# A change to a kernel

A Trainium2 kernel in raw Bass. Each change is traced through the code before it is run; then its result is given, and at the end why.

## The inputs

From the reference program:

~~~python
kernel_name = 'mk_seq_preln_d4_jaxref_r8_3aa8cc'
~~~

The reference program's inputs, by name, type and shape:

~~~text
L0_attn_x: float32 [2, 1024, 128]
L0_attn_gamma_in: float32 [128]
L0_attn_Wq: float32 [128, 1024]
L0_attn_Wk: float32 [128, 1024]
L0_attn_Wv: float32 [128, 1024]
L0_attn_gnn_w: float32 [2, 64, 64]
L0_attn_gnn_b: float32 [2, 64]
L0_attn_lin_w: float32 [64, 64]
L0_attn_lin_b: float32 [64]
L0_attn_Wo: float32 [1024, 128]
L0_attn_gamma_out: float32 [128]
L0_ffn_W1: float32 [128, 512]
L0_ffn_b1: float32 [512]
L0_ffn_quantum_phases: float32 [512]
L0_ffn_quantum_weights_real: float32 [512]
L0_ffn_quantum_weights_imag: float32 [512]
L0_ffn_W2: float32 [512, 128]
L0_ffn_b2: float32 [128]
L1_attn_w_qkv: float32 [192, 128]
L1_attn_w_out: float32 [128, 64]
L1_attn_b_out: float32 [128]
L1_ffn_Wg: float32 [128, 8]
L1_ffn_bg: float32 [8]
L1_ffn_W1: float32 [8, 128, 128]
L1_ffn_b1: float32 [8, 128]
L1_ffn_W2: float32 [8, 128, 128]
L1_ffn_b2: float32 [8, 128]
L2_attn_wg_w: float32 [128, 128]
L2_attn_wg_b: float32 [128]
L2_attn_wq_w: float32 [128, 128]
L2_attn_wq_b: float32 [128]
L2_attn_wk_w: float32 [128, 128]
L2_attn_wk_b: float32 [128]
L2_attn_wv_w: float32 [128, 128]
L2_attn_wv_b: float32 [128]
L2_attn_out_w: float32 [128, 128]
L2_attn_out_b: float32 [128]
L2_ffn_router_w: float32 [8, 128]
L2_ffn_wg: float32 [8, 128, 512]
L2_ffn_wu: float32 [8, 128, 512]
L2_ffn_wd: float32 [8, 512, 128]
L3_attn_W_in: float32 [128, 512]
L3_attn_conv_w: float32 [256, 4]
L3_attn_conv_b: float32 [256]
L3_attn_W_x: float32 [256, 40]
L3_attn_W_dt: float32 [8, 256]
L3_attn_b_dt: float32 [256]
L3_attn_A_log: float32 [256, 16]
L3_attn_D: float32 [256]
L3_attn_W_out: float32 [256, 128]
L3_ffn_gate_w: float32 [8, 128]
L3_ffn_gate_b: float32 [8]
L3_ffn_expert_bias: float32 [8]
L3_ffn_w1: float32 [8, 128, 512]
L3_ffn_b1: float32 [8, 512]
L3_ffn_w2: float32 [8, 512, 128]
L3_ffn_b2: float32 [8, 128]
~~~

## The kernel

This version passes the check below. Parts that the changes do not touch are left out, as marked.

~~~python
from contextlib import ExitStack
import concourse.bass as bass
from concourse import mybir
ALU = mybir.AluOpType
ACT = mybir.ActivationFunctionType
F32 = mybir.dt.float32
F32R = mybir.dt.float32r
BF16 = mybir.dt.bfloat16
I32 = mybir.dt.int32
AX_X = mybir.AxisListType.X
P = 128
NB = 2
SEQ = 1024
TOK = NB * SEQ
TT = TOK // P
ST = SEQ // P
# ... lines 17 to 32 left out
def ln_stats(dve, step, work, src, tiles, waits=None):
    st, mv, ve = work["stats"], work["mv"], work["ve"]
    for t in range(tiles):
        if waits:
            waits(t)
        step.mark(dve.bn_stats(st[:, t, :], src[:, t, :]))
    dve.wait_ge(step.sem, step.n)
    for t in range(tiles):
        step.mark(dve.bn_aggr(mv[:, t, :], st[:, t, :]))
    dve.wait_ge(step.sem, step.n)
    return dve.tensor_scalar(ve[:, 0:tiles], mv[:, 0:tiles, 1], EPS, None, ALU.add)
def ln_rstd(dve, step, work, tiles):
    ve, sd, y, z = work["ve"], work["sd"], work["rstd"], work["newton"]
    step.then_wait(dve, dve.reciprocal(y[:, 0:tiles], sd[:, 0:tiles]))
    step.then_wait(dve, dve.tensor_tensor(z[:, 0:tiles], y[:, 0:tiles], y[:, 0:tiles], ALU.mult))
    step.then_wait(dve, dve.tensor_tensor(z[:, 0:tiles], z[:, 0:tiles], ve[:, 0:tiles], ALU.mult))
    step.then_wait(dve, dve.tensor_scalar(z[:, 0:tiles], z[:, 0:tiles], -0.5, 1.5, ALU.mult, ALU.add))
    step.then_wait(dve, dve.tensor_tensor(y[:, 0:tiles], y[:, 0:tiles], z[:, 0:tiles], ALU.mult))
def ln_work(sb, name, tiles):
    return {
        "stats": sb(name + "_stats", [P, tiles, 6], F32), "mv": sb(name + "_mv", [P, tiles, 2], F32),
        "ve": sb(name + "_ve", [P, tiles], F32), "sd": sb(name + "_sd", [P, tiles], F32),
        "rstd": sb(name + "_rstd", [P, tiles], F32), "newton": sb(name + "_newton", [P, tiles], F32),
# ... lines 56 to 70 left out
def prenorm(nc, name, x, xnT, ident, rounds=1, gamma=None, xn_keep=None, loads=(), gate=None, ahead=()):
    with ExitStack() as ctx:
# ... lines 73 to 75 left out
        bank = [pb(f"turned{n}", [P, 4, P]) for n in range(4)]
# ... lines 77 to 81 left out
        def _(sp):
            for dst, src in loads:
                sp.dma_start(dst[:], src).then_inc(loaded, 16)
            for weights, arrived in ahead:
                for dst, src in weights:
                    sp.dma_start(dst, src).then_inc(arrived, 16)
        @block.vector
        def _(dve):
            step = Count(step_done)
            src = x
            for r in range(rounds):
                ln_stats(dve, step, work, src, TT).then_inc(ve_ready, 1)
                dve.wait_ge(root_ready, r + 1)
                ln_rstd(dve, step, work, TT)
                for t in range(TT):
                    ins = dve.tensor_scalar(xn[:, t, :], src[:, t, :], work["mv"][:, t, 0:1],
# ... lines 98 to 102 left out
                src = xn
# ... lines 104 to 133 left out
def l0_attention(nc, d, x, xnT, ident, norm):
    with ExitStack() as ctx:
# ... lines 136 to 162 left out
        E = sb("E", [P, 2, 36 * P])
        acc = sb("acc", [P, 2, SEQ - P])
# ... lines 165 to 171 left out
        S = sb("S", [P, ST * 2, DH])
        S2 = sb("S2", [P, ST * 2, DH])
        UT = sb("UT", [P, SEQ])
        FT = sb("FT", [P, SEQ])
        AO = sb("AO", [P, ST * 2, DH])
        OT = sb("OT", [P, PAIRS, SEQ])
# ... lines 178 to 185 left out
        agg = [pb(f"agg{n}", [P, 512]) for n in range(2)]
        turn = pb("turn", [P, 4 * P])
        prod = pb("prod", [P, 4 * P])
        pool_step = sem("pool_step")
# ... lines 190 to 197 left out
        acc_done, s_ready, s_read, small_ready = sem("acc_done"), sem("s_ready"), sem("s_read"), sem("small_ready")
        agg1_ready, ut_kept, uturned, ao_done = sem("agg1_ready"), sem("ut_kept"), sem("uturned"), sem("ao_done")
# ... lines 200 to 205 left out
        dve_step, dve_out, y_ready, y_kept = sem("dve_step"), sem("dve_out"), sem("y_ready"), sem("y_kept")
        ve_ready, root_ready = sem("ve_ready"), sem("root_ready")
        ecol = [sum(SEQ - P * k for k in range(jt)) for jt in range(ST)]
        def e_tile(h, jt, it):
            at = ecol[jt] + (it - jt) * P
            return E[:, h, at:at + P]
        def hi(h):
            return slice(h * DH, (h + 1) * DH)
# ... lines 214 to 216 left out
        through = [sum(1 for p in pieces if p[0] <= jt) for jt in range(ST)]
        NMAX = 12
        def pair(r):
            return ring[r][:, :].rearrange("p (h c) -> p h c", c=512)
# ... lines 221 to 240 left out
        def _(sp):
# ... lines 242 to 247 left out
            for b in range(NB):
# ... lines 249 to 251 left out
                if b < NB - 1:
                    weights(slice(0, P), PAIRS * (b + 1))
        @block.gpsimd
        def _(pool):
            pool.memset(one[:, :], 1.0).then_inc(pool_step, 1)
            pool.memset(cap[:, :], 3.0e38).then_inc(pool_step, 1)
            pool.wait_ge(pool_step, 2)
            pool.affine_select(out=cap[:, :], in_=cap[:, :], compare_op=ALU.is_ge, fill=-1.0e38, base=0,
                               pattern=[[1, P]], channel_multiplier=-1).then_inc(pool_step, 1)
            pool.wait_ge(const_in, NCONST)
            def add_bias(src, row):
                return src, gnnb[row][:, :].unsqueeze(1).broadcast_to([P, 4, P])
            def keep_vb(u):
                for c in range(2):
                    pool.wait_ge(v_kept, u * 2 + (c + 1))
                    t = slice(4 * c, 4 * c + 4)
                    pool.tensor_tensor(VB[:, t, :], *add_bias(VH[:, t, :], 0), ALU.add).then_inc(vb_done, 1)
            def body(g, prev, nb):
                wait(pool, s_ready, g)
                for jt in range(1, ST):
                    pool.wait_ge(exp_done, g * NP + through[jt])
                    w = SEQ - P * jt
                    dst = acc[:, :, SEQ - P - w:SEQ - P]
                    if jt == 1:
                        src = E[:, :, P:SEQ]
                    else:
                        src = dst
                        pool.wait_ge(acc_done, g * 7 + (jt - 1))
                    pool.tensor_tensor(dst, src, E[:, :, ecol[jt]:ecol[jt] + w], ALU.add).then_inc(acc_done, 1)
# ... lines 281 to 289 left out
                for c in range(2):
                    pool.wait_ge(gelu1_done, g * 2 + (c + 1))
                    t = slice(4 * c, 4 * c + 4)
                    pool.tensor_tensor(heads8(G, c), F1[:, t, :].rearrange("p a (h w) -> p (a h) w", w=DH),
                                       spread(small[:, 2, 8 * c:8 * c + 8], [P, 8, DH]), ALU.mult).then_inc(own_done, 1)
                for c in range(2):
                    t = slice(4 * c, 4 * c + 4)
# ... lines 297 to 302 left out
        def _(act):
            def keep_hi(src, dst, ready, kept, scale, u):
                act.wait_ge(ready, u + 1)
                act.activation(dst[:, :], src[:, :], ACT.Copy, scale=scale).then_inc(kept, 1)
# ... lines 307 to 309 left out
            def keep_v(u):
                for c in range(2):
# ... lines 312 to 314 left out
                    t = slice(4 * c, 4 * c + 4)
                    act.activation(VH[:, t, :], v[:, :, 0:P], ACT.Copy).then_inc(v_kept, 1)
                    act.activation(VW[:, t, :], v[:, :, P:2 * P], ACT.Copy).then_inc(vw_kept, 1)
            def keep_mrows(u):
                act.wait_ge(mrow_ready, u * 2 + 1)
                act.activation(top[hi(0), :], ring[0][hi(0), :], ACT.Copy, scale=-1.0).then_inc(top_kept, 1)
# ... lines 321 to 333 left out
            def body(g, prev, nb):
                for k in range(NP):
# ... lines 336 to 341 left out
                    at = ecol[jt] + c0
                    act.activation(E[:, :, at:at + n], pair(k % 2)[:, :, 0:n], ACT.Exp).then_inc(exp_done, 1)
                    if k == 9 and nb is not None:
                        keep_comp(g + 1)
                    if k == 10:
                        act.wait_ge(agg1_ready, g * 2 + 1)
                        act.activation(half(UT, 0), agg[0][:, :], ACT.Copy).then_inc(ut_kept, 1)
# ... lines 349 to 354 left out
                act.activation(half(UT, 1), agg[1][:, :], ACT.Copy).then_inc(ut_kept, 1)
# ... lines 356 to 365 left out
                for c in range(2):
# ... lines 367 to 369 left out
                    act.activation(half(UT, c), agg[c][:, :], ACT.Copy).then_inc(u2_kept, 1)
# ... lines 371 to 380 left out
        def _(pe):
            pe.wait_ge(const_in, NCONST)
            pe.wait_ge(cast_done, 4)
            pe.wait_ge(pool_step, 3)
# ... lines 385 to 387 left out
            def project(dst, part, b, ready):
                for c in range(2):
                    mm = pe.matmul(half(dst, c), wp[:, part * P:(part + 1) * P],
# ... lines 391 to 401 left out
            def row_part(u, it, r, c0, c1):
                for h in range(2):
                    mm = pe.matmul(pair(r)[:, h, 0:c1 - c0], QH[hi(h), it * P:(it + 1) * P], KH[hi(h), c0:c1],
                                   start=True, stop=c1 <= it * P)
                if c1 > it * P:
                    for h in range(2):
                        mm = pe.matmul(pair(r)[:, h, it * P - c0:c1 - c0], identb[:, :], mask[:, :], start=False, stop=True)
                mm.then_inc(rowmax_ready, 1)
            def row_scores(u, *tiles):
                for it in tiles:
# ... lines 412 to 435 left out
            def score(u, k):
# ... lines 437 to 442 left out
                keys = slice(jt * P, (jt + 1) * P)
                at = slice(P * jt + c0, P * jt + c0 + n)
                out = pair(k % 2)
                for a, b in ((KH, QH), (KH, QL), (KL, QH)):
                    for h in range(2):
                        pe.matmul(out[:, h, 0:n], a[hi(h), keys], b[hi(h), at], start=a is KH and b is QH, stop=False,
# ... lines 449 to 451 left out
                for h in range(2):
                    mm = pe.matmul(out[:, h, 0:n], part[hi(h), :], top[hi(h), at], start=False, stop=True,
                                   skip_group_check=True)
                mm.then_inc(score_ready, 1)
            def aggregate(feats, jt, c, last=True):
                lo, hi = max(512 * c, P * jt), 512 * (c + 1)
                at = ecol[jt] - P * jt
                for h in range(2):
                    cols = slice(h * DH, (h + 1) * DH)
                    mm = pe.matmul(agg[c][cols, lo - 512 * c:512], feats[:, jt, cols], E[:, h, at + lo:at + hi],
                                   start=(jt == 0), stop=(jt == 4 * c + 3 and last), skip_group_check=True)
                return mm
            def add_own(g, c):
                pe.wait_ge(own_done, g * 2 + (c + 1))
                for t in range(4):
                    at = 8 * c + 2 * t
                    mm = pe.matmul(agg[c][:, t * P:(t + 1) * P], G[:, at:at + 2, :].rearrange("p a w -> p (a w)"), ident[:, :],
# ... lines 469 to 479 left out
            def row_sums(g, prev, *tiles):
                for it in tiles:
# ... lines 482 to 486 left out
                    else:
                        pe.wait_ge(acc_done, g * 7 + it)
                    for h in range(2):
                        src = e_tile(h, 0, 0) if it == 0 else acc[:, h, (it - 1) * P:it * P]
                        mm = pe.matmul(prod[:, 2 * it + h:2 * it + h + 1], src, one[:, :], start=True, stop=True)
                if it == ST - 1:
                    mm.then_inc(s_ready, 1)
            def turn_u(g, prev, c):
                pe.wait_ge(ut_kept, g * 2 + (c + 1))
# ... lines 496 to 501 left out
                for t in range(4):
                    at = (4 * c + t) * P
                    mm = pe.transpose(turn[:, t * P:(t + 1) * P], UT[:, at:at + P], ident[:, :])
                mm.then_inc(uturned, 1)
            def product(l, c, ready):
                for t in range(4):
                    at = (4 * c + t) * P
                    mm = pe.matmul(prod[:, t * P:(t + 1) * P], UT[:, at:at + P], gnn[l][:, :], start=True, stop=True)
                mm.then_inc(ready, 1)
            def product1(g, c):
                pe.wait_ge(ut_kept, g * 2 + (c + 1))
# ... lines 513 to 630 left out
            def last(b):
                pe.wait_ge(ot_kept, 2 * PAIRS * (b + 1))
                for it in range(ST):
                    if it >= 2:
                        pe.wait_ge(y_kept, ST * b + it - 1)
                    for q in range(PAIRS):
                        mm = pe.matmul(agg[it % 2][:, 0:P], OT[:, q, it * P:(it + 1) * P], wo[:, q, :],
                                       start=(q == 0), stop=(q == PAIRS - 1))
                    mm.then_inc(y_ready, 1)
# ... lines 640 to 643 left out
        def _(dve):
            dve.wait_ge(const_in, NCONST)
            dve.wait_ge(pool_step, 3)
# ... lines 647 to 656 left out
            def row_max(u, *tiles):
                for it in tiles:
                    w = (it + 1) * P
                    if it < 4:
                        dve.wait_ge(rowmax_ready, u * NMAX + (it + 1))
                        dve.tensor_reduce(mx[:, :, it], pair(it % 2)[:, :, 0:w], AX_X, ALU.max).then_inc(max_done, 1)
                    else:
                        n = 4 + 2 * (it - 4)
                        dve.wait_ge(rowmax_ready, u * NMAX + (n + 1))
                        dve.tensor_reduce(mx[:, :, it], pair(0)[:, :, :], AX_X, ALU.max).then_inc(max_done, 1)
                        dve.wait_ge(rowmax_ready, u * NMAX + (n + 2))
                        dve.tensor_reduce(mxb[:, :, it - 4], pair(1)[:, :, 0:w - 512], AX_X, ALU.max).then_inc(max_done, 1)
# ... lines 669 to 671 left out
            def keep_mrow(u):
                dve.wait_ge(mrow_ready, u * 2 + 2)
                dve.tensor_scalar(top[hi(1), :], ring[1][hi(1), :], -1.0, None, ALU.mult).then_inc(mrow_kept, 1)
            def own_score(u, jt):
                k = head_piece[jt]
                dve.wait_ge(score_ready, u * NP + (k + 1))
                block = pair(k % 2)[:, :, 0:P]
# ... lines 679 to 682 left out
                for h in range(2):
                    dve.scalar_tensor_tensor(scrap[:, :], pair(k % 2)[:, h, 0:P], 1.0, ident[:, :], ALU.mult, ALU.mult,
# ... lines 685 to 693 left out
            def sums(g):
                step = Count(dve_step, g * UNIT)
                dve.wait_ge(s_ready, g + 1)
# ... lines 697 to 702 left out
                step.then_wait(dve, dve.reciprocal(small[:, 0:2, :], small[:, 0:2, :]))
                dve.tensor_tensor(small[:, 3, :], small[:, 2, :], small[:, 0, :], ALU.mult).then_inc(small_ready, 1)
            def scaled(dst, g, c, ready, done):
                dve.wait_ge(ready, g * 2 + (c + 1))
                dve.tensor_tensor(heads8(dst, c), as_heads(prod), spread(small[:, 0, 8 * c:8 * c + 8], [P, 8, DH]),
# ... lines 708 to 722 left out
            def keep_out(n, at, c):
                dve.wait_ge(ot_ready, n * 2 - (1 - c))
                flat = OT[:, :, :].rearrange("p a b -> p (a b)")
                if isinstance(at, int):
                    dst = OT[:, at - 1, c * 512:(c + 1) * 512]
                else:
                    dst = flat[:, bass.ds(at * SEQ + (c * 512 - SEQ), 512)]
                dve.tensor_scalar(dst, prod[:, :], linb[:, :], None, ALU.add).then_inc(ot_kept, 1)
# ... lines 731 to 772 left out
            def last(b):
# ... lines 774 to 776 left out
                for it in range(ST):
                    dve.wait_ge(y_ready, ST * b + it + 1)
                    dve.tensor_copy(Y[:, it, :], agg[it % 2][:, 0:P]).then_inc(y_kept, 1)
# ... lines 780 to 804 left out
def l0_ffn(nc, d, x, xnT, ident, norm):
    F = d["f0_w1"].shape[1]
    FC = F // P
    with ExitStack() as ctx:
# ... lines 809 to 823 left out
        hid_ready, angle_kept, turns_kept, y_ready = sem("hid_ready"), sem("angle_kept"), sem("turns_kept"), sem("y_ready")
# ... lines 825 to 837 left out
        def _(act):
# ... lines 839 to 852 left out
            def sine(n):
                act.wait_ge(y_ready, n + 1)
# ... lines 855 to 871 left out
        def _(dve):
# ... lines 873 to 878 left out
            def reduce(n):
# ... lines 880 to 886 left out
                dve.tensor_scalar(s, s, PI_IN, -PI_IN, ALU.min, ALU.max).then_inc(y_ready, 1)
# ... lines 888 to 901 left out
                s = x[:, 4 * g:4 * g + 4, :]
                dve.tensor_tensor(s, outp[g % 2][:, :, :], s, ALU.add).then_inc(out_kept, 1)
            for n in range(1, N):
                reduce(n)
                if n % FC == 2 and n > FC:
                    add(n // FC - 1)
            add(3)
        @block.tensor
        def _(pe):
            pe.wait_ge(w_in, 64)
            def down(g):
                if g >= 2:
                    pe.wait_ge(out_kept, g - 1)
                for c in range(FC):
                    pe.wait_ge(act_ready, FC * g + c + 1)
                    for t in range(4):
                        mm = pe.matmul(outp[g % 2][:, t, :], a[:, g % 2, c, t * P:(t + 1) * P], w2[:, c, :],
                                       start=(c == 0 and t == 0), stop=(c == FC - 1), skip_group_check=True)
                mm.then_inc(out_ready, 1)
            def hidden(n):
                g, c = items[n]
                if n >= HIDS:
                    pe.wait_ge(act_ready, n - HIDS + 1)
                pe.matmul(hid[n % HIDS][:, :], w1[:, c * P:(c + 1) * P], xnT[:, g * 512:(g + 1) * 512],
                          start=True, stop=False, skip_group_check=True).then_inc(hid_ready, 1)
            def add_sine(n):
                g, c = items[n]
                pe.wait_ge(sine_done, n + 1)
                pe.wait_ge(angle_kept, n + 1)
                if n == 0:
                    pe.wait_ge(coef_ready, FC)
                pe.matmul(hid[n % HIDS][:, :], diag[:, c, :], y[:, n % WORKS, :], start=False, stop=True,
                          skip_group_check=True).then_inc(sum_ready, 1)
            for n in range(3):
                hidden(n)
            for n in range(N):
                add_sine(n)
                if n + 3 < N:
                    hidden(n + 3)
                if n % FC == 1 and n > FC:
                    down(n // FC - 1)
            down(3)
def l1_attention(nc, d, x, xnT, ident, norm):
    DI = d["a1_out"].shape[0]
    scale = DI ** -0.5
    with ExitStack() as ctx:
        sb, pb, sem = scope(nc, ctx, "l1a")
        wqkv, wout, bout = sb("wqkv", [P, 3 * DI]), sb("wout", [2 * DI, P]), sb("bout", [P, P])
        maskf = sb("maskf", [P, P])
        w_in = sem("w_in")
        norm([(((wqkv[:, :], d["a1_qkv"]), (maskf[:, :], d["cmask"]), (wout[0:DI, :], d["a1_out"]),
                (wout[DI:2 * DI, :], d["a1_out"]), (bout[:, :], d["a1_bout"].partition_broadcast(P))), w_in)])
        mask, identb = sb("mask", [P, P], BF16), sb("identb", [P, P], BF16)
        identr, part = sb("identr", [P, P], F32R), sb("part", [P, P], F32R)
        one = sb("one", [P, 1])
        QH, KH, QL, KL = (sb(n, [P, SEQ], F32R) for n in ("QH", "KH", "QL", "KL"))
        top = sb("top", [P, SEQ], F32R)
        E = sb("E", [P, 2, 36 * P])
        acc = sb("acc", [P, 2, SEQ - P])
        VH = sb("VH", [P, ST, P])
        UT = sb("UT", [P, SEQ])
        mx, mxb = sb("mx", [P, 2, ST], F32R), sb("mxb", [P, 2, ST // 2], F32R)
        rs = sb("rs", [P, 2, ST])
        ring = [pb(f"ring{n}", [P, SEQ]) for n in range(2)]
        agg = [pb(f"agg{n}", [P, 512]) for n in range(2)]
        vp = [pb(f"vp{n}", [P, 512]) for n in range(2)]
        pool_step, cast_done = sem("pool_step"), sem("cast_done")
        q_ready, k_ready, v_ready, v_kept = sem("q_ready"), sem("k_ready"), sem("v_ready"), sem("v_kept")
        q_hi, k_hi, q_lo, k_lo = sem("q_hi"), sem("k_hi"), sem("q_lo"), sem("k_lo")
        rowmax_ready, max_done, max_all = sem("rowmax_ready"), sem("max_done"), sem("max_all")
        mrow_ready, top_kept, mrow_kept = sem("mrow_ready"), sem("top_kept"), sem("mrow_kept")
        score_ready, exp_done, masked, acc_done = sem("score_ready"), sem("exp_done"), sem("masked"), sem("acc_done")
        agg_ready, ut_kept, s_ready, rs_ready = sem("agg_ready"), sem("ut_kept"), sem("s_ready"), sem("rs_ready")
        y_ready, y_added = sem("y_ready"), sem("y_added")
        ecol = [sum(SEQ - P * k for k in range(jt)) for jt in range(ST)]
        pieces = [(jt, c0) for jt in range(ST) for c0 in range(0, SEQ - P * jt, 512)]
        through = [sum(1 for p in pieces if p[0] <= jt) for jt in range(ST)]
        def hi(b):
            return slice(b * DI, (b + 1) * DI)
        def pair(r):
# ... lines 982 to 987 stand in the diff
            pool.memset(one[:, :], 1.0).then_inc(pool_step, 1)
            pool.wait_ge(w_in, 80)
            pool.wait_ge(k_lo, 1)
            pool.tensor_tensor(x[:, :, :], x[:, :, :], bout[:, :].unsqueeze(1).broadcast_to([P, TT, P]),
                               ALU.add).then_inc(pool_step, 1)
            for jt in range(ST):
                pool.wait_ge(exp_done, through[jt])
                for b in range(2):
# ... lines 996 to 1009 stand in the diff
            act.activation(QH[:, :], ring[0][:, :], ACT.Copy, scale=scale).then_inc(q_hi, 1)
            act.wait_ge(k_ready, 1)
            act.activation(KH[:, :], ring[1][:, :], ACT.Copy).then_inc(k_hi, 1)
            for b in range(2):
                act.wait_ge(v_ready, b + 1)
                act.activation(VH[:, :, hi(b)], vp[b][:, :].rearrange("p (t w) -> p t w", w=DI), ACT.Copy).then_inc(v_kept, 1)
            act.wait_ge(mrow_ready, 1)
            act.activation(top[hi(0), :], ring[0][hi(0), :], ACT.Copy, scale=-1.0).then_inc(top_kept, 1)
            for k, (jt, c0) in enumerate(pieces):
                act.wait_ge(score_ready, k + 1)
                n = min(512, SEQ - P * jt - c0)
                at = ecol[jt] + c0
                act.activation(E[:, :, at:at + n], pair(k % 2)[:, :, 0:n], ACT.Exp).then_inc(exp_done, 1)
                if k == 10:
                    act.wait_ge(agg_ready, 1)
                    act.activation(half(UT, 0), agg[0][:, :], ACT.Copy).then_inc(ut_kept, 1)
            act.wait_ge(agg_ready, 2)
            act.activation(half(UT, 1), agg[1][:, :], ACT.Copy).then_inc(ut_kept, 1)
        @block.tensor
        def _(pe):
            pe.wait_ge(w_in, 80)
            def project(dst, at, ready):
                for c in range(2):
                    for b in range(2):
                        mm = pe.matmul(dst[hi(b), c * 512:(c + 1) * 512], wqkv[:, at:at + DI],
                                       xnT[:, b * SEQ + c * 512:b * SEQ + (c + 1) * 512], start=True, stop=True)
                mm.then_inc(ready, 1)
            def values(b):
                for t in range(ST):
                    mm = pe.matmul(vp[b][:, t * DI:(t + 1) * DI], xnT[:, b * SEQ + t * P:b * SEQ + (t + 1) * P],
                                   wqkv[:, 2 * DI:3 * DI], start=True, stop=True)
                mm.then_inc(v_ready, 1)
            def row_part(it, r, c0, c1):
                for b in range(2):
                    mm = pe.matmul(pair(r)[:, b, 0:c1 - c0], QH[hi(b), it * P:(it + 1) * P], KH[hi(b), c0:c1],
                                   start=True, stop=c1 <= it * P)
                if c1 > it * P:
                    for b in range(2):
                        mm = pe.matmul(pair(r)[:, b, it * P - c0:c1 - c0], identb[:, :], mask[:, :], start=False, stop=True)
                mm.then_inc(rowmax_ready, 1)
            def row_scores(it):
                w = (it + 1) * P
                if it < 4:
                    if it == 0:
                        pe.wait_ge(cast_done, 4)
                        pe.wait_ge(q_lo, 1)
                        pe.wait_ge(k_hi, 1)
                    elif it == 1:
                        pe.wait_ge(k_lo, 1)
                    else:
                        pe.wait_ge(max_done, it - 1)
                    row_part(it, it % 2, 0, w)
                else:
                    for r in range(2):
                        pe.wait_ge(max_done, 3 + r if it == 4 else 4 + 2 * (it - 5) + (r + 1))
                        row_part(it, r, 512 * r, min(w, 512 * (r + 1)))
            def score(k):
                jt, c0 = pieces[k]
                if k == 0:
                    pe.wait_ge(top_kept, 1)
                elif k > 1:
                    pe.wait_ge(exp_done, k - 1)
                n = min(512, SEQ - P * jt - c0)
                keys = slice(jt * P, (jt + 1) * P)
                at = slice(P * jt + c0, P * jt + c0 + n)
                out = pair(k % 2)
                for a, q in ((KH, QH), (KH, QL), (KL, QH)):
                    for b in range(2):
                        pe.matmul(out[:, b, 0:n], a[hi(b), keys], q[hi(b), at], start=a is KH and q is QH, stop=False,
                                  skip_group_check=True)
                if k == 0:
                    pe.wait_ge(mrow_kept, 1)
                for b in range(2):
                    mm = pe.matmul(out[:, b, 0:n], part[hi(b), :], top[hi(b), at], start=False, stop=True,
                                   skip_group_check=True)
                mm.then_inc(score_ready, 1)
            def attend(jt):
                pe.wait_ge(exp_done, through[jt])
                pe.wait_ge(masked, 2 * jt + 2)
                for c in range(2):
                    if c == 0 and jt >= 4:
                        continue
                    lo, end = max(512 * c, P * jt), 512 * (c + 1)
                    at = ecol[jt] - P * jt
                    for b in range(2):
                        mm = pe.matmul(agg[c][hi(b), lo - 512 * c:512], VH[:, jt, hi(b)], E[:, b, at + lo:at + end],
                                       start=(jt == 0), stop=(jt == 4 * c + 3), skip_group_check=True)
                    if jt == 4 * c + 3:
                        mm.then_inc(agg_ready, 1)
            def row_sums(*tiles):
                for it in tiles:
                    if it == 0:
                        pe.wait_ge(pool_step, 1)
                        pe.wait_ge(masked, 2)
                    else:
                        pe.wait_ge(acc_done, it)
# ... lines 1106 to 1113 stand in the diff
            row_scores(0)
            row_scores(1)
            values(1)
            for it in range(2, ST):
                row_scores(it)
            pe.wait_ge(max_all, 1)
            for b in range(2):
                for it in range(ST):
                    mm = pe.matmul(ring[b][:, it * P:(it + 1) * P], mx[:, b, it:it + 1].broadcast_to([P, P]),
                                   identr[:, :], start=True, stop=True)
                mm.then_inc(mrow_ready, 1)
            score(0)
            score(1)
            pe.wait_ge(v_kept, 2)
            for jt in range(ST):
                if jt < ST - 1:
                    for k in range(through[jt], through[jt + 1]):
                        score(k)
                if jt == 5:
# ... lines 1133 to 1148 stand in the diff
            dve.wait_ge(pool_step, 1)
            dve.tensor_copy(mask[:, :], maskf[:, :]).then_inc(cast_done, 1)
            dve.tensor_copy(identb[:, :], ident[:, :]).then_inc(cast_done, 1)
            dve.tensor_copy(identr[:, :], ident[:, :]).then_inc(cast_done, 1)
            dve.tensor_scalar(part[:, :], one[:, 0:1].broadcast_to([P, P]), 1.0 / DI, None, ALU.mult).then_inc(cast_done, 1)
            dve.wait_ge(q_hi, 1)
            dve.scalar_tensor_tensor(QL[:, :], ring[0][:, :], scale, QH[:, :], ALU.mult, ALU.subtract).then_inc(q_lo, 1)
            dve.wait_ge(k_hi, 1)
            dve.tensor_tensor(KL[:, :], ring[1][:, :], KH[:, :], ALU.subtract).then_inc(k_lo, 1)
            for it in range(ST):
                w = (it + 1) * P
                if it < 4:
                    dve.wait_ge(rowmax_ready, it + 1)
                    dve.tensor_reduce(mx[:, :, it], pair(it % 2)[:, :, 0:w], AX_X, ALU.max).then_inc(max_done, 1)
                else:
                    n = 4 + 2 * (it - 4)
                    dve.wait_ge(rowmax_ready, n + 1)
                    dve.tensor_reduce(mx[:, :, it], pair(0)[:, :, :], AX_X, ALU.max).then_inc(max_done, 1)
                    dve.wait_ge(rowmax_ready, n + 2)
                    dve.tensor_reduce(mxb[:, :, it - 4], pair(1)[:, :, 0:w - 512], AX_X, ALU.max).then_inc(max_done, 1)
            dve.wait_ge(max_done, 12)
# ... lines 1170 to 1187 stand in the diff
    step.then_wait(dve, dve.tensor_reduce(best, score, AX_X, ALU.max))
    step.then_wait(dve, dve.tensor_tensor(rank, score, spread(best, shape), ALU.is_ge))
    step.then_wait(dve, dve.tensor_tensor(rank, rank, prio, ALU.mult))
    step.then_wait(dve, dve.tensor_reduce(best, rank, AX_X, ALU.max))
    step.then_wait(dve, dve.tensor_tensor(pick, rank, spread(best, shape), ALU.is_equal))
def gate_top1(nc, name, d, keys, x, ident, pick, norm):
    wkey, bkeys, b2key = keys
    with ExitStack() as ctx:
        sb, pb, sem = scope(nc, ctx, name)
        wg, b2 = sb("wg", [P, NE]), sb("b2", [NE, P])
        bias = [sb(f"bias{n}", [P, NE]) for n in range(len(bkeys))]
        prio = sb("prio", [P, NE])
        score, rank, best = sb("score", [P, TT, NE]), sb("rank", [P, TT, NE]), sb("best", [P, TT])
        pickT = sb("pickT", [NE, TT, P])
        lg = pb("lg", [P, TT, NE])
        loads = [(wg, d[wkey]), (b2, d[b2key]), (prio, d["prio"].partition_broadcast(P))]
        norm(loads + [(t, d[k].partition_broadcast(P)) for t, k in zip(bias, bkeys)], (wg, lg))
        pt = [pb(f"pt{n}", [NE, 4, P]) for n in range(2)]
        bb = [pb(f"bb{n}", [P, 4, P]) for n in range(2)]
        dve_step, pick_ready = sem("dve_step"), sem("pick_ready")
        pt_ready, pt_kept, bb_ready, bb_added = sem("pt_ready"), sem("pt_kept"), sem("bb_ready"), sem("bb_added")
        block = ctx.enter_context(nc.Block(no_gpsimd_drain=True))
        @block.tensor
        def _(pe):
            pe.wait_ge(pick_ready, 1)
            for g in range(4):
                if g >= 2:
                    pe.wait_ge(pt_kept, g - 1)
                for t in range(4):
                    mm = pe.transpose(pt[g % 2][:, t, :], pick[:, 4 * g + t, :], ident[:, :])
                mm.then_inc(pt_ready, 1)
                pe.wait_ge(pt_kept, g + 1)
                if g >= 2:
                    pe.wait_ge(bb_added, g - 1)
                for t in range(4):
                    mm = pe.matmul(bb[g % 2][:, t, :], pickT[:, 4 * g + t, :], b2[:, :], start=True, stop=True)
                mm.then_inc(bb_ready, 1)
        @block.scalar
        def _(act):
            for g in range(4):
                act.wait_ge(pt_ready, g + 1)
                act.activation(pickT[:, 4 * g:4 * g + 4, :], pt[g % 2][:, :, :], ACT.Copy).then_inc(pt_kept, 1)
        @block.vector
        def _(dve):
            step = Count(dve_step)
            shape = [P, TT, NE]
            src = lg
            for t in bias:
                step.then_wait(dve, dve.tensor_tensor(score[:, :, :], src[:, :, :],
                                                      t[:, :].unsqueeze(1).broadcast_to(shape), ALU.add))
                src = score
            first_best(dve, step, pick[:, :, :], score[:, :, :], best[:, :], rank[:, :, :],
                       prio[:, :].unsqueeze(1).broadcast_to(shape), shape)
            dve.engine_nop().then_inc(pick_ready, 1)
            for g in range(4):
                dve.wait_ge(bb_ready, g + 1)
                s = x[:, 4 * g:4 * g + 4, :]
                dve.tensor_tensor(s, bb[g % 2][:, :, :], s, ALU.add).then_inc(bb_added, 1)
def dense_weights(nc, ctx, name, d, keys):
    upkeys, b1key, downkey = keys
    F = d[upkeys[0]].shape[1]
    FC = F // P
    sb, pb, sem = scope(nc, ctx, name + "w")
    up = [[sb(f"up{j}_{u}", [P, F]) for u in range(len(upkeys))] for j in range(2)]
    down = [sb(f"down{j}", [P, FC, P]) for j in range(2)]
    b1 = [sb(f"b1_{j}", [P, FC]) for j in range(2)]
    w_in = [sem("w_in0"), sem("w_in1")]
    ahead = []
    for e in range(2):
        rows = slice(e * P, (e + 1) * P)
        first = [(up[e][u][:, :], d[k][rows, :]) for u, k in enumerate(upkeys)]
        first += [(down[e][:, :, :].rearrange("p a b -> p (a b)"), d[downkey][rows, :])]
        if b1key is not None:
            first += [(b1[e][:, :], d[b1key][rows, :])]
        ahead += [(first, w_in[e])]
    return (up, down, b1, w_in), ahead
def experts_dense(nc, name, kind, d, keys, x, xnT, cw, held):
    upkeys, b1key, downkey = keys
    NU = len(upkeys)
    F = d[upkeys[0]].shape[1]
# ... lines 1268 to 1367 left out
def l2_attention(nc, d, x, xnT, ident, norm):
    NH = 16
    W = 3 * P + 1
    with ExitStack() as ctx:
# ... lines 1372 to 1384 left out
        O, OT = sb("O", [P, TT, P]), sb("OT", [P, TT, P])
# ... lines 1386 to 1457 left out
        def _(act):
            act.wait_ge(w_in, 7 * 16)
            for b in range(NB):
# ... lines 1461 to 1463 left out
                s = slice(b * ST, (b + 1) * ST)
# ... lines 1465 to 1474 left out
        def _(dve):
            step = Count(dve_step)
            dve.wait_ge(w_in, 7 * 16)
            for b in range(NB):
                s = slice(b * ST, (b + 1) * ST)
# ... lines 1480 to 1492 left out
                step.then_wait(dve, dve.reciprocal(KGV[:, s, P:2 * P], KGV[:, s, P:2 * P]))
# ... lines 1494 to 1504 left out
            for n in range(TT // 2):
                dve.wait_ge(num_ready, n + 1)
                ps = ring[n % 2][:, 0:2 * (P + NH)].rearrange("p (j w) -> p j w", j=2)
                s = slice(2 * n, 2 * n + 2)
                step.then_wait(dve, dve.tensor_scalar(z[:, s, :], ps[:, :, P:P + NH], 1e-6, None, ALU.add))
                step.then_wait(dve, dve.reciprocal(z[:, s, :], z[:, s, :]))
# ... lines 1511 to 1528 left out
def l2_moe(nc, d, x, xnT, ident, norm):
    with ExitStack() as ctx:
# ... lines 1531 to 1538 left out
        with ExitStack() as early:
# ... lines 1540 to 1542 left out
            lg = early.enter_context(nc.psum_tensor("moe_lg", [P, TT, NE], F32))
# ... lines 1544 to 1547 left out
def route_slots(nc, d, ident, lg, prio, digits, same, pickrow, XR, XS, idx, W, slots, Y, w_in, slots_set, y_set):
    R = P // NE
    DIGITS = 8
    with ExitStack() as ctx:
# ... lines 1552 to 1575 left out
        dve_step, pool_step = sem("dve_step"), sem("pool_step")
# ... lines 1577 to 1579 left out
        def _(sp):
# ... lines 1581 to 1583 left out
            sp.wait_ge(pool_step, 1)
# ... lines 1585 to 1593 left out
        def _(pool):
            step = Count(pool_step)
# ... lines 1596 to 1604 left out
            pool.wait_ge(pool_step, step.n)
# ... lines 1606 to 1637 left out
        def _(dve):
# ... lines 1639 to 1647 left out
            step.then_wait(dve, dve.reciprocal(tot[:, :], tot[:, :]))
# ... lines 1649 to 1656 left out
            step.then_wait(dve, dve.reciprocal(tot[:, :], tot[:, :]))
# ... lines 1658 to 1661 left out
            dve.wait_ge(pool_step, 6)
# ... lines 1663 to 1718 left out
def expert_slots(nc, x, ident, XR, XS, idx, W, slots, Y, w_in, slots_set, y_set):
    FC = 4
    with ExitStack() as ctx:
# ... lines 1722 to 1764 left out
        def _(pe):
# ... lines 1766 to 1774 left out
            def up(e):
                for c in range(FC):
                    n = e * FC + c
                    wait(pe, act_ready, n - 1)
                    cols = slice(e * CAP, (e + 1) * CAP)
# ... lines 1780 to 1782 left out
            def down(e):
                pe.wait_ge(act_ready, (e + 1) * FC)
                for j, s0, s1 in tiles_of(e):
                    if s0 == j * P and j >= 4:
                        pe.wait_ge(out_kept, j - 3)
                    r = slice(s0 - j * P, s1 - j * P)
# ... lines 1789 to 1846 left out
def l3_moe(nc, d, x, xnT, ident, out, norm):
    with ExitStack() as ctx:
# ... lines 1849 to 1860 left out
        with ExitStack() as early:
# ... lines 1862 to 1865 left out
            lg = early.enter_context(nc.psum_tensor("me3_lg", [P, TT, NE], F32))
# ... lines 1867 to 1871 left out
def gate_slots(nc, d, lg, prio, before, bias, b1, XR, XS, idx, eid, pick, b1t, W1, W2, slots, w1_in, w2_in, slots_set):
    with ExitStack() as ctx:
# ... lines 1874 to 1879 left out
        tileno, after, eidf = sb("tileno", [P, TJ]), sb("after", [P, TJ, NE]), sb("eidf", [P, TJ])
# ... lines 1881 to 1885 left out
        dve_step, pool_step, ids_made, blank_ready = sem("dve_step"), sem("pool_step"), sem("ids_made"), sem("blank_ready")
# ... lines 1887 to 1897 left out
        def _(pool):
            step = Count(pool_step)
# ... lines 1900 to 1908 left out
            pool.wait_ge(pool_step, step.n)
# ... lines 1910 to 1913 left out
            pool.wait_ge(pool_step, step.n)
            pool.wait_ge(ids_made, 1)
        @block.tensor
        def _(pe):
            pe.wait_ge(pool_step, 7)
# ... lines 1919 to 1932 left out
        def _(dve):
            step = Count(dve_step)
            shape = [P, TT, NE]
            src = lg
            for t in bias:
                step.then_wait(dve, dve.tensor_tensor(score[:, :, :], src[:, :, :],
                                                      t[:, :].unsqueeze(1).broadcast_to(shape), ALU.add))
                src = score
# ... lines 1941 to 1943 left out
            dve.wait_ge(pool_step, 7)
# ... lines 1945 to 1985 left out
        bank = [pb(f"bank{n}", [P, 4, P]) for n in range(4)]
# ... lines 1987 to 2117 left out
def l3_mixer(nc, d, x, xnT, ident, norm):
    DI = d["m_conv"].shape[0]
    HALF = DI // P
# ... lines 2121 to 2124 left out
    with ExitStack() as ctx:
# ... lines 2126 to 2131 left out
        wout = sb("wout", [P, HALF, P])
        sel1 = sb("sel1", [96, 2 * NS])
        w_in = sem("w_in")
        loads = ((win, "m_win"), (conv, "m_conv3"), (convb, "m_convb"), (wdt8, "m_wx_dt"), (wbc, "m_wx_bc"), (wdt, "m_wdt"),
                 (bdt, "m_bdt"), (A, "m_alog3"), (Dp, "m_D"), (wout, "m_wout"), (sel1, "sel32"))
        NW = 16 * len(loads)
        norm([([(dst[:], d[k]) for dst, k in loads], w_in)])
# ... lines 2139 to 2167 left out
        scanned, summed, y_ready = sem("scanned"), sem("summed"), sem("y_ready")
# ... lines 2169 to 2186 left out
        def _(pe):
# ... lines 2188 to 2249 left out
            for b in range(NB):
                pe.wait_ge(ysum_ready, HALF * (b + 1))
                for g in range(2):
                    for t in range(4):
                        for h in range(HALF):
                            tok = b * SEQ + (4 * g + t) * P
                            mm = pe.matmul(outp[b][:, g * 512 + t * P:g * 512 + (t + 1) * P], XC[:, h, tok:tok + P], wout[:, h, :],
# ... lines 2257 to 2307 left out
        def _(pool):
# ... lines 2309 to 2314 left out
            def finish(b, h):
                s = XC[:, h, b * SEQ:(b + 1) * SEQ]
                pool.wait_ge(ysum_read, HALF * b + h + 1)
                pool.tensor_tensor(s, s, SZ[:, h, b * SEQ:(b + 1) * SEQ], ALU.mult).then_inc(ysum_ready, 1)
            for k in range(PIECES):
# ... lines 2320 to 2327 left out
                if n == 3 and b:
                    finish(b - 1, h)
# ... lines 2330 to 2332 left out
            for h in range(HALF):
                finish(NB - 1, h)
        @block.vector
        def _(dve):
# ... lines 2337 to 2349 left out
            for b in range(NB):
                c = slice(b * SEQ, (b + 1) * SEQ)
# ... lines 2352 to 2354 left out
            for b in range(NB):
                c = slice(b * SEQ, (b + 1) * SEQ)
# ... lines 2357 to 2380 left out
            for h in range(HALF):
                for b in range(NB):
                    c = slice(b * SEQ, (b + 1) * SEQ)
                    dve.tensor_tensor(du_of(h, b), DT[:, h, c], XC[:, h, c], ALU.mult).then_inc(du_ready, 1)
            def finish(b, h):
                s = XC[:, h, b * SEQ:(b + 1) * SEQ]
                dve.wait_ge(summed, HALF * (NS * (b + 1) - 1) + h + 1)
                dve.scalar_tensor_tensor(s, s, Dp[:, h:h + 1], ysum[h][:, :], ALU.mult, ALU.add).then_inc(ysum_read, 1)
            for k in range(PIECES):
# ... lines 2390 to 2393 left out
                for c in range(2):
                    half = slice(c * 512, (c + 1) * 512)
# ... lines 2396 to 2400 left out
                if n == 1 and b:
                    finish(b - 1, h)
# ... lines 2403 to 2408 left out
            for h in range(HALF):
                finish(NB - 1, h)
            for b in range(NB):
                for g in range(2):
                    dve.wait_ge(out_ready, NB * b + g + 1)
                    s = x[:, b * ST + 4 * g:b * ST + 4 * g + 4, :]
                    dve.tensor_tensor(s, outp[b][:, g * 512:(g + 1) * 512].rearrange("p (t w) -> p t w", t=4), s,
                                      ALU.add).then_inc(y_ready, 1)
def more_layouts(a, out):
# ... lines 2418 to 2426 left out
    for h in range(2):
        r = slice(h * DH, (h + 1) * DH)
# ... lines 2429 to 2534 left out
~~~

## The check

Each version is built for the chip and then run in the instruction-level simulator with its race detector on. The run must end, and the outputs must be finite and agree with the reference within bounds. A version can fail by a data race, a semaphore race, a deadlock, NaN or inf, wrong values, a read of memory that it has not written, or a refusal by the build. The simulator fills memory that was never written with NaN and refuses most reads of bytes that still belong to an earlier tile.

## Change 1, to the kernel above

~~~diff
--- before.py
+++ after.py
@@ -982,6 +982,8 @@
             return ring[r][:, :].rearrange("p (h c) -> p h c", c=512)
         def half(t, c):
             return t[:, c * 512:(c + 1) * 512]
+        def out_of(c, b):
+            return pair(1)[:, b, :] if c else (agg[0], vp[1])[b][:, :]
         block = ctx.enter_context(nc.Block(no_gpsimd_drain=True))
         @block.gpsimd
         def _(pool):
@@ -996,14 +998,6 @@
                     tile = E[:, b, ecol[jt]:ecol[jt] + P]
                     pool.affine_select(out=tile, in_=tile, compare_op=ALU.is_ge, fill=0.0, base=0,
                                        pattern=[[1, P]], channel_multiplier=-1).then_inc(masked, 1)
-                if jt:
-                    w = SEQ - P * jt
-                    dst = acc[:, :, P * (jt - 1):SEQ - P]
-                    src = E[:, :, P:SEQ] if jt == 1 else dst
-                    pool.wait_ge(masked, 2 * jt + 2)
-                    if jt > 1:
-                        pool.wait_ge(acc_done, jt - 1)
-                    pool.tensor_tensor(dst, src, E[:, :, ecol[jt]:ecol[jt] + w], ALU.add).then_inc(acc_done, 1)
         @block.scalar
         def _(act):
             act.wait_ge(q_ready, 1)
@@ -1106,8 +1100,16 @@
                     for b in range(2):
                         src = E[:, b, 0:P] if it == 0 else acc[:, b, (it - 1) * P:it * P]
                         mm = pe.matmul(vp[0][:, b * ST + it:b * ST + it + 1], src, one[:, :], start=True, stop=True)
-                if it == ST - 1:
+                if it in (4, ST - 1):
                     mm.then_inc(s_ready, 1)
+            def outputs(c):
+                pe.wait_ge(ut_kept, c + 1)
+                for t in range(4):
+                    for b in range(2):
+                        it = 4 * c + t
+                        mm = pe.matmul(out_of(c, b)[:, t * P:(t + 1) * P], UT[hi(b), it * P:(it + 1) * P], wout[hi(b), :],
+                                       start=True, stop=True)
+                mm.then_inc(y_ready, 1)
             project(ring[0], 0, q_ready)
             project(ring[1], DI, k_ready)
             values(0)
@@ -1133,16 +1135,11 @@
                     row_sums(0, 1, 2)
                 if jt == 6:
                     row_sums(3, 4)
+                if jt == 7:
+                    outputs(0)
                 attend(jt)
             row_sums(5, 6, 7)
-            for c in range(2):
-                pe.wait_ge(ut_kept, c + 1)
-                for t in range(4):
-                    for b in range(2):
-                        it = 4 * c + t
-                        mm = pe.matmul(pair(c)[:, b, t * P:(t + 1) * P], UT[hi(b), it * P:(it + 1) * P], wout[hi(b), :],
-                                       start=True, stop=True)
-                mm.then_inc(y_ready, 1)
+            outputs(1)
         @block.vector
         def _(dve):
             dve.wait_ge(w_in, 80)
@@ -1170,18 +1167,30 @@
             dve.tensor_tensor(mx[:, :, 4:8], mx[:, :, 4:8], mxb[:, :, :], ALU.max).then_inc(max_all, 1)
             dve.wait_ge(mrow_ready, 2)
             dve.tensor_scalar(top[hi(1), :], ring[1][hi(1), :], -1.0, None, ALU.mult).then_inc(mrow_kept, 1)
-            dve.wait_ge(s_ready, 1)
-            dve.reciprocal(rs[:, :, :].rearrange("p a b -> p (a b)"), vp[0][:, 0:2 * ST]).then_inc(rs_ready, 1)
-            dve.wait_ge(rs_ready, 1)
-            dve.wait_ge(pool_step, 2)
-            for c in range(2):
+            def row_total(jt):
+                dst = acc[:, :, P * (jt - 1):SEQ - P]
+                src = E[:, :, P:SEQ] if jt == 1 else dst
+                dve.wait_ge(masked, 2 * jt + 2)
+                if jt > 1:
+                    dve.wait_ge(acc_done, jt - 1)
+                dve.tensor_tensor(dst, src, E[:, :, ecol[jt]:ecol[jt] + SEQ - P * jt], ALU.add).then_inc(acc_done, 1)
+            def finish(c):
+                tiles = slice(4 * c, 4 * c + 4)
+                dve.wait_ge(s_ready, c + 1)
+                dve.reciprocal(rs[:, :, tiles], vp[0][:, 0:2 * ST].rearrange("p (b t) -> p b t", t=ST)[:, :, tiles]).then_inc(rs_ready, 1)
+                dve.wait_ge(rs_ready, c + 1)
+                dve.wait_ge(pool_step, 2)
                 dve.wait_ge(y_ready, c + 1)
                 for t in range(4):
                     for b in range(2):
                         it = 4 * c + t
                         s = x[:, b * ST + it, :]
-                        dve.scalar_tensor_tensor(s, pair(c)[:, b, t * P:(t + 1) * P], rs[:, b, it:it + 1], s,
+                        dve.scalar_tensor_tensor(s, out_of(c, b)[:, t * P:(t + 1) * P], rs[:, b, it:it + 1], s,
                                                  ALU.mult, ALU.add).then_inc(y_added, 1)
+            for jt in range(1, ST):
+                row_total(jt)
+            for c in range(2):
+                finish(c)
             dve.wait_ge(y_added, 2 * ST)
 NE = 8
 def first_best(dve, step, pick, score, best, rank, prio, shape):
~~~

### Trace

1. The diff, hunk by hunk, all in `l1_attention`.
- Hunk 1 adds `out_of(c, b)`: c=1 gives `pair(1)[:, b, :]` (the two banks of `ring[1]`); c=0 gives `agg[0]` for b=0 and `vp[1]` for b=1.
- Hunk 2 removes the GpSimd adds into `acc`, with their waits on `masked` and `acc_done`.
- Hunk 3 makes `row_sums` increment `s_ready` at it=4 as well as it=7, and adds `outputs(c)` (waits `ut_kept`, writes `out_of`, increments `y_ready`).
- Hunk 4 calls `outputs(0)` before `attend(7)` and `outputs(1)` at the end.
- Hunk 5 adds `row_total(jt)` on VectorE (`acc`, `E`, `masked`, `acc_done`) and `finish(c)`, which takes the reciprocal of four columns per batch out of `vp[0]` and reads `out_of`.

2. Numbers. Widths are 1024, 896, 768, 640, 512, 384, 256, 128, so jt 0 to 3 have two pieces and jt 4 to 7 one: 12 pieces, `through` = [2, 4, 6, 8, 9, 10, 11, 12]. PSUM allocation is unchanged: `ring` 4 banks, `agg` 2, `vp` 2. TensorE order at the end: jt=5: score(10), `row_sums(0, 1, 2)`, attend(5); jt=6: score(11), `row_sums(3, 4)`, attend(6); jt=7: `outputs(0)`, attend(7); `row_sums(5, 6, 7)`; `outputs(1)`.

3. `row_total`, operands. `dst` is `[P, 2, SEQ - P*jt]`: 896 columns at jt=1, 512 at jt=4, 128 at jt=7, equal to the `E` slice. All are SBUF from partition 0, so both inputs start in the same quadrant. Is `E` written before it is read? `masked >= 2*jt+2` follows `pool.wait_ge(exp_done, through[jt])`, which covers every piece of rows up to jt. At jt=1 `src = E[:, :, P:SEQ]` belongs to row 0, covered by `exp_done >= 4`. The accumulate on `dst` is closed by `dve.wait_ge(acc_done, jt - 1)`.

4. Does TensorE's read of `acc` meet a later VectorE write? `row_sums(it)` reads columns `(it-1)*P:it*P` after `acc_done >= it`. `row_total(it+1)` writes from column `P*it` upward, so the ranges are disjoint. `acc_done` has one producer and reaches 7.

5. Deadlock? `row_total(jt)` needs `exp_done >= through[jt]`, hence score(through[jt]-1). `row_sums(0, 1, 2)` needs `acc_done >= 2`, i.e. piece 5, issued long before. `row_sums(3, 4)` needs piece 8. `outputs(0)` needs `ut_kept >= 1`, which ScalarE gives after exp 10 and `agg_ready >= 1` (attend(3)). `row_total(7)` needs exp 11, from score(11) at jt=6. No TensorE wait depends on `finish`. No cycle forms.

6. `outputs(0)`, b=0, writes `agg[0]`. The last reader is `act.activation(half(UT, 0), agg[0]...)`, closed by `pe.wait_ge(ut_kept, 1)`. attend(7) skips c=0, so nothing later writes `agg[0]`. Each matmul has `start=True, stop=True` on its own 128 columns; the flag clears bits, and the data of earlier columns stays.

7. `outputs(0)`, b=1, writes `vp[1]`. Its reader is the `VH` copy, and `pe.wait_ge(v_kept, 2)` precedes it. The b=0 and b=1 matmuls use different row tiles and go to different banks, so they cannot collide. `finish(0)` reads both banks after `y_ready >= 1`, and TensorE writes neither again.

8. `outputs(1)` writes `pair(1)`, last read by exp 11 (11 % 2 = 1). attend(7) waits `exp_done >= 12` first. `finish(1)` reads after `y_ready >= 2`. That buffer is ordered.

9. `s_ready`. Increments come at it=4 (value 1) and it=7 (value 2), each on the b=1 matmul. The Trainium skill, page "TensorE: Matmul & The Clock Gate", states that matmuls start and end in program order, so value 1 covers columns 0 to 4 and 8 to 12. `finish(0)` reads columns 0 to 3 and 8 to 11; `finish(1)` reads 4 to 7 and 12 to 15 after value 2. Every read is of written data. `rs` halves are disjoint and guarded by `rs_ready`.

10. Does `finish(0)`'s read of `vp[0]` meet `row_sums(5, 6, 7)`? Those matmuls write columns 5, 6, 7, 13, 14, 15 of the same bank on all 128 partitions. The bytes differ from those read. The Trainium skill, page "PSUM — Partial Sum Buffer", states that a TensorE write and a VectorE read in one bank and quadrant collide even at disjoint columns, and that the guard must be by bank. So an order is needed.

11. Is the read ordered before the writes? TensorE's waits there are `acc_done >= 5, 6, 7`. All seven `row_total` calls come before `finish(0)` in the VectorE stream, so these increments precede the reciprocal and say nothing about it. There is no `pe.wait_ge(rs_ready, ...)`.

12. Is the read ordered after the writes? The reciprocal waits only on `s_ready >= 1`, given at it=4, before attend(6). VectorE's other knowledge comes through `masked >= 16`, then `exp_done >= 12`, then score(11), which precedes `row_sums(3, 4)`. `dve.wait_ge(y_ready, 1)` comes after the reciprocal, and `outputs(0)` precedes `row_sums(5, 6, 7)` anyway. Nothing orders it.

13. How close in time? `row_total(7)` completes and raises `acc_done` to 7. That releases the two matmuls of `row_sums(7)` into `vp[0]`, while VectorE goes straight on to the reciprocal, whose `s_ready >= 1` has long been met. Both accesses start from the same event. TensorE may instead still be in attend(7) or `row_sums(5, 6)`; in each case the writes remain unordered with the read. In the passing version the single reciprocal waited for it=7, after all writes to the bank; the split removed that order.

14. Remaining places. The update of `x` still waits `pool_step >= 2`, and each `it`, `b` pair touches its own tile. `y_added` reaches 2 × 4 × 2 = 16 = `2 * ST`. `y_ready` and `rs_ready` each have one producer and exact waits. The reciprocal has one PSUM input with shape `[P, 2, 4]`, matching `rs[:, :, tiles]`. The `scalar_tensor_tensor` has one PSUM tensor input, an SBUF pointer scalar and an SBUF tensor, all from partition 0.

15. Weighing. Values, shapes, semaphore counts and progress all close. The one open fault is the `vp[0]` bank: the reciprocal in `finish(0)` reads it while `row_sums(5, 6, 7)` writes other columns of it, with no semaphore in either direction on any schedule. The bytes are disjoint, so a detector that compared only addresses would let it through; the check counts a PSUM bank conflict as a race. The forecast is a data race on that bank.

Verdict before the run: it fails with a data race (chance of passing: 22 in 100).

### Result

The version failed with a data race.

~~~text
PsumBankConflict: PSUM bank conflict (core 0): PE WRITE(l1a_vp0) and the earlier DVE READ(l1a_vp0) both use PSUM bank 6, partitions 0-31, and nothing orders them: the earlier instruction is DVE instruction #1343 and engine PE is only synchronized with DVE instructions through #1340.
Prior Instruction I-6134 : DVE Reciprocal wait:S[l1a_s_ready]>=1 out=[dt.float32@l1a_rs_set:[[16, 128], [8, 2], [1, 4]]] in=[dt.float32@l1a_vp0_set:[[512, 128], [8, 2], [1, 4]]]  update:S[l1a_rs_ready]++1
Current Instruction I-6056 :  PE Matmult wait:S[l1a_acc_done]>=5 out=[dt.float32@l1a_vp0_set+5:[[512, 128], [1, 1]]] in=[dt.float32@l1a_one_set:[[1, 128], [1, 1]], dt.float32@l1a_acc_set+512:[[1792, 128], [1, 128]]] start_tensor_calc=True stop_tensor_calc=True tile_size=(128, 128) tile_position=(0, 0) 
~~~

## Trying a fix

Steps 10 to 13 found this fault: DVE instruction #1343 is the reciprocal of `finish(0)`, the PE write with `acc_done` >= 5 is `row_sums(5)`, and PE knows DVE only through #1340, `row_total(5)`. TensorE must wait for `rs_ready` >= 1 before those writes.

~~~diff
--- before.py
+++ after.py
@@ -1139,4 +1139,5 @@
                     outputs(0)
                 attend(jt)
+            pe.wait_ge(rs_ready, 1)
             row_sums(5, 6, 7)
             outputs(1)
~~~

The wait puts the first reciprocal's read of `vp[0]` before all six later matmuls into that bank. The new risk is a deadlock, but that reciprocal needs only the row totals and `s_ready` >= 1, whose producers TensorE issues before the wait; its wait on `y_ready` comes later. The second increment of `rs_ready` follows `s_ready` >= 2, hence this wait. The other banks read by `finish` are not written again, so a pass is likely. Chance of passing: 91 in 100.

The patched version passed the check.

The passing run confirms that the added wait orders the first reciprocal before the later `vp[0]` writes without a deadlock; the patched version was not run on a chip. It cures the fault and keeps the whole change. `row_sums(5)` and `row_sums(6)` give up any overlap with `row_total(6)` and `row_total(7)`. "must wait for `rs_ready`" is too strong: the reciprocal placed before `row_total(5)` would be ordered by `acc_done` (not run).

## Why change 1 failed

The rule that decides comes from the message and from the Trainium skill, page "PSUM — Partial Sum Buffer": two engines in one bank and quadrant collide even at disjoint columns. Before the change, `s_ready` rose only at `it == ST - 1`, so the single reciprocal followed every write to the bank.

A run on a chip goes wrong when the two accesses overlap in time (not run): that page reports an error status and, in most cases, wrong data for the colliding reader.

The trace in hindsight. The forecast was right. Steps 10 to 12 decided it, and they hold but for one phrase: in step 10, that the guard "must be by bank" is stricter than the rule, which goes by bank and quadrant. The read and the writes here cover all four quadrants, so nothing turns on it. Step 13 dwelt on the it=7 matmuls but also listed it=5 and 6; the message names the it=5 write. The result bears out step 15: the detector tracks banks, not only addresses. Step 8's order for `pair(1)` stands unchanged in the patched version. The trace named no second fault, and the run of the patched version showed none.

To carry over. When a PSUM read is moved earlier, list the accesses by other engines to the same bank in the quadrants that the read covers, at any columns, and check that semaphores order each of them before or after the read.
